# A change to a kernel

A Trainium2 kernel in raw Bass. Each change is traced through the code before it is run; then its result is given, and at the end why.

## The inputs

From the reference program:

~~~python
kernel_name = 'mk_adaln_d2_jaxref_r8_f45a03'
~~~

The reference program's inputs, by name, type and shape:

~~~text
L0_attn_data: float32 [1, 2048, 512]
L0_attn_mask: int32 [512, 512]
L0_attn_weight: float32 [512, 512]
L0_attn_bias: float32 [512]
L0_ffn_gate_w: float32 [1376, 512]
L0_ffn_up_w: float32 [1376, 512]
L0_ffn_down_w: float32 [512, 1376]
L0_ffn_gate_a: float32 [16, 512]
L0_ffn_gate_b: float32 [1376, 16]
L0_ffn_up_a: float32 [16, 512]
L0_ffn_up_b: float32 [1376, 16]
L0_ffn_down_a: float32 [16, 1376]
L0_ffn_down_b: float32 [512, 16]
L0_c: float32 [1, 512]
L0_wmod: float32 [512, 3072]
L1_attn_W_in: float32 [2048, 512]
L1_attn_conv_w: float32 [1024, 4]
L1_attn_conv_b: float32 [1024]
L1_attn_W_x: float32 [64, 1024]
L1_attn_W_dt: float32 [1024, 32]
L1_attn_b_dt: float32 [1024]
L1_attn_A_log: float32 [1024, 16]
L1_attn_D: float32 [1024]
L1_attn_W_out: float32 [512, 1024]
L1_ffn_base_W: float32 [512, 512]
L1_ffn_router_W: float32 [8, 512]
L1_ffn_lora_A: float32 [8, 512, 16]
L1_ffn_lora_B: float32 [8, 16, 512]
L1_c: float32 [1, 512]
L1_wmod: float32 [512, 3072]
~~~

## The kernel

This version passes the check below. Parts that the changes do not touch are left out, as marked.

~~~python
from contextlib import ExitStack
from concourse import mybir
F32 = mybir.dt.float32
F16 = mybir.dt.float16
I32 = mybir.dt.int32
U32 = mybir.dt.uint32
ALU = mybir.AluOpType
ACT = mybir.ActivationFunctionType
X = mybir.AxisListType.X
P = 128
T = 2048
D = 512
# ... lines 13 to 18 left out
CH = 256
TT = CH // P
NCH = T // CH
DI = 1024
# ... lines 23 to 31 left out
DG = 4
NDG = KI // DG
AHEAD = 4
STEPS = NDG * NS
# ... lines 36 to 65 left out
def value(k, per, j):
    return k * per + (j + 1)
def build(nc, A, out):
    with ExitStack() as ctx:
# ... lines 70 to 90 left out
        b_in = sb("b_in", [P, KI])
# ... lines 92 to 100 left out
        W = {"wi_h": wi_h, "wi_l": wi_l, "wo": wo, "ba_h": ba_h, "ba_l": ba_l, "lb": lb,
             "wx": wx, "ra_h": ra_h, "ra_l": ra_l, "ident": ident, "mhalf": mhalf,
             "epsilon": epsilon, "sel": sel, "rows": rows, "b_in": b_in, "silu_c": silu_c, "h_h": h_h, "h_l": h_l, "x2": x2,
# ... lines 104 to 125 left out
def products(pe, out, left, right, first=True, last=True):
# ... lines 127 to 132 left out
def layer_0(nc, A, x2_dram, W, c, sb, ps, sems):
# ... lines 134 to 176 left out
    S = sems("x_loaded xb_done stats_done aggr_done veps_done rstd_done norm_done hT_done t_mm t_hi t_lo "
             "lin_mm o_used x1_done x1r_done gu_mm sil_done hid_done hid_hi hid_lo down_mm x2_done "
             "wm_loaded wm_used st_loaded st_pre st_hi st_used prep_step prep_sum prep_mm prep_read "
             "cvec_loaded act_begun dve_begun wmod_0 wmod_1 wmod_2 wmod_used mod_done stage_0 stage_1 stage_2 stage_3 stage_4 stage_5 "
             "stage_pre stage_hi stage_lo stage_lo_p lora_loaded lora_hi lora_split lora_mm d_loaded "
             "mask_mm bias_loaded nmr0_done", c)
# ... lines 183 to 226 left out
    def _(sp):
# ... lines 228 to 268 left out
        sp.dma_start(W["ga_bias"][:], A["bias"].to_broadcast([P, D])).then_inc(S["bias_loaded"], 16)
# ... lines 270 to 293 left out
        def prep(k):
# ... lines 295 to 313 left out
            if k == 6:
                sp.wait_ge(S["st_used"], 9)
                sp.dma_start(stage[32:34, 0:DI], A["conv_row"].to_broadcast([2, DI])).then_inc(S["st_loaded"], 16)
        def chunk(k):
            sp.wait_ge(S["t_mm"], value(k, 4, 3))
# ... lines 319 to 323 left out
        def store(k):
            sp.wait_ge(S["x2_done"], value(k, TT, 1))
# ... lines 326 to 348 left out
    def _(pe):
# ... lines 350 to 423 left out
        def prep(k):
# ... lines 425 to 430 left out
            for t, src in enumerate(srcs):
                dst = ps_t[:, t].rearrange("p k q -> p (k q)")[:, 0:src.shape[-1]]
                pe.matmul(dst, all_one[:].to_broadcast([P, P]), src, start=True, stop=True).then_inc(S["prep_mm"], 1)
# ... lines 434 to 491 left out
    def _(act):
# ... lines 493 to 508 left out
        def silu(k, m):
            rows = hid_rows(m)
            act.wait_ge(S["gu_mm"], value(k, KH, m))
# ... lines 512 to 589 left out
    def _(pool):
# ... lines 591 to 603 left out
        def add_bias(n):
            pool.wait_ge(S["x_loaded"], n * 16 + 16)
            pool.wait_ge(S["x1_done"], n * TT)
            nc.gpsimd.tensor_tensor(xb[:], xa[:], W["ga_bias"][:].unsqueeze(1).to_broadcast([P, TT, D]), ALU.add)\
              .then_inc(S["xb_done"], 1)
        def inv_std(e):
            pool.wait_ge(S["aggr_done"], e * TT + TT)
            nc.gpsimd.tensor_tensor(veps[:], mv[:, :, 1], W["epsilon"][:], ALU.add).then_inc(S["veps_done"], 1)
            pool.wait_ge(S["veps_done"], e + 1)
            nc.gpsimd.tensor_tensor(rstd[:], veps[:], W["mhalf"][:, 0:TT], ALU.pow).then_inc(S["rstd_done"], 1)
        def hidden_low(k, m):
            rows = hid_rows(m)
            pool.wait_ge(S["hid_hi"], value(k, KH, m))
# ... lines 617 to 622 left out
            pool.sem_inc(W["met"], 1)
# ... lines 624 to 645 left out
    def _(dve):
# ... lines 647 to 654 left out
                dve.sem_inc(W["met"], 1)
# ... lines 656 to 666 left out
        def hidden(k, m):
            rows = hid_rows(m)
            dve.wait_ge(S["sil_done"], value(k, KH, m))
# ... lines 670 to 672 left out
        def add_linear(n, first):
            for t in range(TT):
# ... lines 675 to 682 left out
                nc.vector.tensor_tensor(x1[:, t], scaled[:], xb[:, t], ALU.add).then_inc(S["x1_done"], 1)
                dve.wait_ge(S["x1_done"], n * TT + (t + 1))
        def add_swiglu(k, t, last):
# ... lines 686 to 690 left out
            nc.vector.scalar_tensor_tensor(x1r[:, t], scaled[:], 1.0, x1r[:, t], ALU.mult, ALU.add,
                                           accum_out=W["x2_sum"][:, at:at + 1]).then_inc(S["x2_done"], 1)
            dve.wait_ge(S["x2_done"], value(k, TT, t))
# ... lines 694 to 698 left out
        def weighted_sum(dst, parts, cols):
            op = nc.vector.tensor_scalar(dst, parts[0], cols[0], None, ALU.mult)
            for part, col in zip(parts[1:], cols[1:]):
                stepped(op)
                op = nc.vector.scalar_tensor_tensor(dst, part, col, dst, ALU.mult, ALU.add)
# ... lines 704 to 709 left out
        def diagonal(dst, src):
            stepped(nc.vector.tensor_tensor(picked, src, W["ident"][:].unsqueeze(1).to_broadcast([P, KD, P]), ALU.mult))
            stepped(nc.vector.tensor_reduce(dst, picked, X, ALU.add))
        def adaln(m, t):
# ... lines 714 to 722 left out
            else:
                dst = (shift1, scale1)[m % 3][:, m // 3]
                diagonal(dst, ps_t[:, t])
                if m % 3:
                    stepped(nc.vector.tensor_scalar(dst, dst, 1.0, WS, ALU.add, ALU.mult))
# ... lines 728 to 731 left out
        def win_bias(j):
            if j == 0:
                op = nc.vector.tensor_scalar(bsum[:], stage[:], shift1[:, 0, j:j + 1], None, ALU.mult)
            else:
                op = nc.vector.scalar_tensor_tensor(bsum[:], stage[:], shift1[:, 0, j:j + 1], bsum[:], ALU.mult, ALU.add)
# ... lines 737 to 740 left out
        def wout(a):
            dve.wait_ge(S["st_loaded"], 16 * (5 + a))
            stepped(nc.vector.tensor_tensor(W["wo"][:, 4 * a:4 * a + 4], stage[:].rearrange("p (k n) -> p k n", n=D),
                                            gate1[:].unsqueeze(1).to_broadcast([P, 4, D]), ALU.mult))
            dve.sem_inc(S["st_used"], 1)
        def in_bias():
            for t in range(TT):
                reads[0] += 1
                dve.wait_ge(S["prep_mm"], reads[0])
                diagonal(W["b_in"][:, t * KD:(t + 1) * KD], ps_t[:, t])
# ... lines 751 to 760 left out
        def base_times():
            dve.wait_ge(S["st_loaded"], 16 * 7)
            v = stage[:].rearrange("p (k n) -> p k n", n=D)
            nc.vector.tensor_tensor(v, v, gate1[:].unsqueeze(1).to_broadcast([P, KD, D]), ALU.mult).then_inc(S["st_pre"], 1)
# ... lines 765 to 838 left out
        def adaln_0(i):
# ... lines 840 to 849 left out
            else:
                dst = (W["shift0"], W["scale0"])[m % 3][:, m // 3]
                stepped(nc.vector.tensor_scalar(dst, src[:, 0:KD], 1.0 if m % 3 else 0.0, None, ALU.add))
# ... lines 853 to 856 left out
        def add_lora(n):
# ... lines 858 to 860 left out
            nc.vector.scalar_tensor_tensor(st, st, WS, ps_lora[:, 0:HID], ALU.mult, ALU.add).then_inc(S["stage_pre"], 1)
# ... lines 862 to 865 left out
        def add_down_lora(q):
# ... lines 867 to 870 left out
            nc.vector.scalar_tensor_tensor(st, st, WS, ps_o[0:rows, 0:len(tiles)].rearrange("p t n -> p (t n)"), ALU.mult, ALU.add)\
# ... lines 872 to 878 left out
        nc.vector.tensor_copy(silu_cb, W["silu_c"][:, 0, :].unsqueeze(2).to_broadcast([P, KD, P])).then_inc(S["dve_begun"], 1)
# ... lines 880 to 887 left out
        nc.vector.tensor_reduce(mask_sum, early[0].bitcast(I32).rearrange("p (b w) -> p b w", w=32), X, ALU.add).then_inc(S["dve_begun"], 1)
# ... lines 889 to 896 left out
        nc.vector.scalar_tensor_tensor(blocks, blocks, WS, mask_on.unsqueeze(2).to_broadcast([P, KD * NB, 32]), ALU.mult, ALU.mult)\
# ... lines 898 to 909 left out
        nc.vector.tensor_tensor(xb[:], xb[:], W["ga_bias"][:].unsqueeze(1).to_broadcast([P, TT, D]), ALU.add).then_inc(S["xb_done"], 1)
# ... lines 911 to 954 left out
def layer_1(nc, A, x2_dram, bt_dram, out, W, c, sb, ps, sems):
# ... lines 956 to 960 left out
    w_dt = sb("w_dt", [P, DI], F32, c)
# ... lines 962 to 973 left out
    tsb = sb("tsb", [P, CH], F32, c)
    b_all = sb("b_all", [P, NS, CH], F32, c)
    c_all = sb("c_all", [P, KC, CH], F32, c)
    ab = sb("ab", [P, KI, CH], F32, c)
    relu = sb("relu", [P, DG, CH], F32, c)
    dt = sb("dt", [P, KI, CH], F32, c)
    dtu = sb("dtu", [P, DG, CH], F32, c)
    sg = sb("sg", [P, KI, CH], F32, c)
    dbu = sb("dbu", [P, AHEAD, DG, CH], F32, c)
    h = sb("h", [P, RING, DG, CH], F32, c)
    carry = sb("carry", [P, STEPS, DG], F32, c)
    decay0 = sb("decay0", [P, KI, NS], F32, c)
    fold = sb("fold", [P, STEPS, DG], F32, c)
# ... lines 987 to 1004 left out
    top = sb("top", [P, TT, 8], F32, c)
# ... lines 1006 to 1015 left out
    ps_h = ps("ps_h", [P, TT, D], c)
    ps_m = ps("ps_m", [P, 2, D], c)
    ps_s = ps("ps_s", [P, D], c)
    ps_o = ps("ps_o1", [P, D], c)
    S = sems("w1_loaded begun made diag_more aneg_done "
# ... lines 1021 to 1024 left out
             "du_done dt_mm dt_abs dt_exp dt_ln dt_done dtu_done c_done "
             "exp_half b0_done dbu_done decay0_done fold_done scan_half carry_done hT_done hT_used joined init_done hc_done hc_used c_in "
# ... lines 1027 to 1029 left out
    b_in = (S["b_0"], S["b_1"], S["b_2"], S["b_3"])
# ... lines 1031 to 1042 left out
        return (i * ADDS + add_of_step(s)) * TT + (t + 1)
    def joined_at(i, g, t):
        return (i * NDG + g) * TT + (t + 1)
    def on_pool(s):
        return s % NS < KC
    def use_of_step(s):
        return (s // NS) * (NS - KC + 1) + s % NS - KC + 1
    def use_of_join(g):
        return g * (NS - KC + 1)
    def on_pool_before(i, s):
        return i * (NDG * KC) + (s // NS) * KC + s % NS
    def half_at(i, s, half):
        return (i * STEPS + s) * 2 + (half + 1)
    def x_bank(m, first=False):
        if first:
            return (ps_m[:, 0], ps_m[:, 1], ps_s, ps_h[:, 0], ps_h[:, 1])[m % 5][:, 0:CH]
        return ps_m[:, m % 3, 0:CH] if m % 3 < 2 else ps_s[:, 0:CH]
    def on_dve(m):
# ... lines 1061 to 1067 stand in the diff
            return (ps_o, ps_s)[m - 2][:, 0:CH]
        return ps_m[:, m // 2 % 2, m % 2 * CH:(m % 2 + 1) * CH]
    def gate_pair(m):
        return ps_m[:, m // 2 % 2].rearrange("p (k t) -> p k t", k=2)
    def base_bank(t):
        return ps_s if t else ps_o
    def mid_bank(n):
        return ps_s[:, 0:TT * P] if n is None else ps_m[:, 0, 0:TT * P]
    def wx_bank(first):
        return (ps_o if first else ps_m[:, 1])[0:RDT + 2 * NS, 0:CH]
    def t3_bank(t):
        return ps_m[:, 0] if t else ps_s[:]
    def turned_at(i, use, t):
        return (i * USES + use) * TT + (t + 1)
    block = c.enter_context(nc.Block())
    @block.sync
    def _(sp):
        sp.dma_start(a_neg[:], A["A_log"]).then_inc(S["w1_loaded"], 16)
        sp.wait_ge(S["pad_done"], 1)
        sp.dma_start(w_dt[0:RDT, :], A["W_dt"]).then_inc(S["w1_loaded"], 16)
        sp.dma_start(w_dt[ONE_ROW:ONE_ROW + 1, :], A["b_dt"]).then_inc(S["w1_loaded"], 16)
        def load_xa(n):
            sp.dma_start(xa[:], x2_v[n]).then_inc(S["xa_loaded"], 16)
        def spread_b(n, first):
            sp.wait_ge(S["tsb_done"], n + 1)
            sp.dma_start(bt_dram[n].rearrange("a (s t) -> (a s) t", s=NS + KC), tsb[RDT:RDT + NS + KC, :]).then_inc(S["bt_stored"], 16)
            sp.wait_ge(S["bt_stored"], n * 16 + 16)
            for q in range(4):
                if not first:
                    sp.wait_ge(S["dbu_done"], (n - 1) * STEPS + (NS + BQ * q + BQ))
                sp.dma_start(b_all[:, BQ * q:BQ * q + BQ, :],
                             bt_dram[n][:, BQ * q * CH:(BQ * q + BQ) * CH].to_broadcast([P, BQ * CH])
                             .rearrange("p (s t) -> p s t", s=BQ)).then_inc(b_in[q], 16)
                if q == 0:
                    if not first:
                        sp.wait_ge(S["hc_done"], n * (NDG * KC))
                    sp.dma_start(c_all[:], bt_dram[n][:, NS * CH:].to_broadcast([P, KC * CH])
# ... lines 1105 to 1120 left out
        def store(p):
            sp.wait_ge(S["out_done"], value(p, TT, 1))
# ... lines 1123 to 1139 left out
    def _(pe):
# ... lines 1141 to 1167 left out
        def x_tile(n, m, first):
# ... lines 1169 to 1177 left out
            else:
                if m % 3 == 2:
                    take_s(S["u_done"], value(n, KI, m))
# ... lines 1181 to 1185 left out
        def gate_tile(n, m, first=False):
            if first and m > 1:
                if m == 3:
                    take_s(S["gate_sg"], 4)
            elif m == 0:
                pe.wait_ge(S["u_done"], n * KI + (KI - 1))
            elif m == 2:
                pe.wait_ge(S["dt_abs"], n * KI + KI)
            elif m == 4:
                pe.wait_ge(S["dt_abs"], n * KI + KI - 2)
                if n > 1:
                    pe.wait_ge(S["mid_in"], n - 1)
            elif m == 6:
                pe.wait_ge(S["dt_abs"], n * KI + KI)
                pe.wait_ge(S["gate_sg"], n * KI + 4)
            cols = slice(DI + m * P, DI + (m + 1) * P)
            dst = gate_bank(m, first)
            products(pe, dst, [(W["wi_h"][:, k, cols], W["wi_l"][:, k, cols]) for k in range(KD)], h3, True, False)
            pe.matmul(dst, W["rows"][:, m * P:(m + 1) * P], W["sel"][:, 0:CH], start=False, stop=True).then_inc(S["gate_mm"], 1)
# ... lines 1205 to 1214 stand in the diff
            for k in range(KI):
                mm = pe.matmul(wx_bank(False), W["wx"][:, k], u[:, k, :], start=(k == 0), stop=(k == KI - 1))
            mm.then_inc(S["wx_mm"], 1)
        def wx_first(k):
            pe.wait_ge(S["u_done"], k + 1)
            mm = pe.matmul(wx_bank(True), W["wx"][:, k], u[:, k, :], start=(k == 0), stop=(k == KI - 1))
            if k == KI - 1:
                mm.then_inc(S["wx_mm"], 1)
        def turn_ss(n):
            take_s(S["ssn_done"], n * 2 + 2)
            pe.wait_ge(S["ss_in"], n + 1)
            pe.sem_inc(W["met"], 1)
            for t in range(TT):
                tr = pe.transpose(ps_s[:, t * 64:(t + 1) * 64], ss_t[:, t * P:(t + 1) * P], W["ident"][0:64, 0:64])
            tr.then_inc(S["ss_mm"], 1)
        def turn_tsb(n):
            take_s(S["b0_done"], n + 1)
            pe.sem_inc(W["met"], 1)
            for t in range(TT):
                pe.transpose(ps_s[0:RDT + NS + KC, t * P:(t + 1) * P], ssn[:, t, 0:RDT + NS + KC], W["ident"][:])
            pe.matmul(ps_s[:, CH:CH + NS], W["ident"][:, 0:1].to_broadcast([P, P]), ssn[:, 0, RDT:RDT + NS], start=True, stop=True)\
                .then_inc(S["tsb_mm"], 1)
        def convolve(n, m, first=False):
# ... lines 1238 to 1247 left out
        def init_acc(i, g):
            pe.wait_ge(S["du_done"], i * NDG + (g + 1))
            for t in range(TT):
                for j in range(DG):
                    tr = pe.matmul(ps_h[:, t, j * P:(j + 1) * P], ab[:, g * DG + j, t * P:(t + 1) * P], W["ident"][:], is_transpose=True,
                                   start=False, stop=False, skip_group_check=True)
            tr.then_inc(S["init_done"], 1)
        def add_h(i, s, first):
            begin, last = s % NS == 0, s % NS == KC - 1
            pe.wait_ge(S["hc_done"], on_pool_before(i, s) + 1)
            for t in range(TT):
                if begin and not (first and s == 0):
                    pe.wait_ge(S["hT_used"], added_at(i, s - 1, t) if s else added_at(i - 1, STEPS - 1, t))
                for j in range(DG):
                    tr = pe.matmul(ps_h[:, t, j * P:(j + 1) * P], h[:, s % RING, j, t * P:(t + 1) * P], W["ident"][:],
# ... lines 1263 to 1267 left out
        def turn_h(i, s):
            pe.wait_ge(S["scan_half"], half_at(i, s, 1))
            for t in range(TT):
# ... lines 1271 to 1274 left out
                for j in range(DG):
                    tr = pe.transpose(ps_h[:, t, j * P:(j + 1) * P], h[:, s % RING, j, t * P:(t + 1) * P], W["ident"][:])
                tr.then_inc(S["hT_done"], 1)
        def turn_y(i, m):
            take_s(S["y_done"], value(i, KI // 2, m // 2))
            if m % DG == 0:
                pe.wait_ge(S["hT_used"], added_at(i, NS - 1 if m == 0 else STEPS - 1, TT - 1))
# ... lines 1282 to 1285 left out
        def out_projection(p, q, first=False):
            t, part = q // 4, q % 4
            if t == 0:
                pe.wait_ge(S["y_done"], value(p, KI // 2, part))
            if q == 0 and not first:
                pe.wait_ge(S["out_done"], value(p - 1, TT, 0))
# ... lines 1292 to 1298 left out
        def out_projection_last(part, t):
            if part == 0 and t == 0:
                pe.wait_ge(S["gate_sg"], NCH * KI)
            if t == 0 or part > 1:
                pe.wait_ge(S["y_done"], value(LASTC, KI // 2, part))
            tok = slice(t * P, (t + 1) * P)
            for k in (2 * part, 2 * part + 1):
                mm = pe.matmul(ps_m[:, t], y[:, k, tok], W["wo"][:, k], start=(k == 0), stop=(k == KI - 1))
            if part == 3:
                mm.then_inc(S["wo_mm"], 1)
        def experts_last():
            for t in range(TT):
                tok = slice(t * P, (t + 1) * P)
                products(pe, ps_m[:, t], [(h4_h[:, k, tok], h4_l[:, k, tok]) for k in range(KD)],
                         [(W["ba_h"][:, k], W["ba_l"][:, k]) for k in range(KD)], True, False)
                pe.matmul(ps_m[:, t], W["sel"][:, 2 * CH:], W["rows"][:, 0:D], start=False, stop=False)
            turn_mid(LASTC, None)
            pe.wait_ge(S["mid_in"], NCH)
            for t in range(TT):
                pe.matmul(ps_m[:, t], mid_t[:, t], W["lb"][:], start=False, stop=True).then_inc(S["base_mm"], 1)
# ... lines 1319 to 1338 left out
        def experts(p, q):
# ... lines 1340 to 1343 left out
            if part == 0:
                if t == 0:
                    pe.wait_ge(S["rl_done"], p + 1)
                else:
                    take_s(S["out_done"], value(p, TT, 1))
# ... lines 1349 to 1352 left out
        def tokens(p, t):
# ... lines 1354 to 1359 left out
        def iteration(i, p, n, first, second):
            for s in range(STEPS):
# ... lines 1362 to 1430 left out
                if p is not None:
                    for q in (BASE_LAST if n is None else BASE_AT).get(s, ()):
                        experts(p, q)
                    for t in (TOK_LAST if n is None else TOK_AT).get(s, ()):
                        tokens(p, t)
# ... lines 1436 to 1476 left out
            dt_tile(0, m, True)
        gate_tile(0, 2, True)
        gate_tile(0, 3, True)
        iteration(0, None, 1, True, False)
        iteration(1, 0, 2, False, True)
        for i in range(2, LASTC):
            iteration(i, i - 1, i + 1, False, False)
        iteration(LASTC, LASTC - 1, None, False, False)
        for m in range(DG, KI, 2):
            turn_y(LASTC, m)
        for part, t in ((2, 0), (2, 1), (3, 0), (3, 1)):
            out_projection_last(part, t)
        for t in range(TT):
            turn_in(LASTC, t, ps_h[:, t], S["t4_mm"], S["norm_b"], True)
        router(LASTC, True)
        experts_last()
    @block.scalar
# ... lines 1494 to 1500 stand in the diff
            for half in range(2):
                if not (first and s == 0):
                    act.wait_ge(S["scan_half"], i * (2 * STEPS) + (2 * s + half - 1))
                if half:
                    if s:
                        keep_state(i, s - 1)
                    elif not first:
                        keep_state(i - 1, STEPS - 1)
                for j in (2 * half, 2 * half + 1):
# ... lines 1510 to 1515 stand in the diff
                act.wait_ge(S["scan_half"], i * (2 * STEPS) + 2 * (s - AHEAD + 2))
            nc.scalar.activation(dbu[:, s % AHEAD:s % AHEAD + 2, :, 0], fold[:, s:s + 2, :], ACT.Copy)
        def first_decay(n, g):
            act.wait_ge(S["dt_done"], n * 2 + (g + 1))
            for m in range(g * DG, (g + 1) * DG):
                op = nc.scalar.activation(decay0[:, m, :], a_neg[:, m, :], ACT.Exp, scale=dt[:, m, 0:1])
            op.then_inc(S["decay0_done"], 1)
# ... lines 1523 to 1533 stand in the diff
        def variance_b(p):
            act.wait_ge(S["x3_done"], p * TT + TT)
            nc.scalar.activation(nms_b[:], x3_sum[:], ACT.Copy, scale=-1.0 / (D * ROOT)).then_inc(S["nms_b"], 1)
            act.wait_ge(S["nms_b"], p + 1)
            act.wait_ge(S["base_mm"], p * TT)
            act.wait_ge(*((S["aggr_b"], p * TT) if p else (S["aggr_a"], TT)))
            for t in range(TT):
                nc.scalar.activation(squares_to[t], x3[:, t], ACT.Square, scale=1.0 / ROOT, bias=nms_b[:, t:t + 1],
                                     accum_out=var_b[:, t:t + 1]).then_inc(S["aggr_b"], 1)
        def normalise(n, src, ready, norm):
            act.wait_ge(ready, n + 1)
            for t in range(TT):
                nc.scalar.activation(xa[:, t], src[:, t], ACT.Identity, scale=rstd[:, t:t + 1], bias=nmr[:, t:t + 1])\
                  .then_inc(norm, 1)
        def low(done, t, mm, lo, dst, src):
            act.wait_ge(mm, done)
            nc.scalar.activation(dst[:, :, t * P:(t + 1) * P], src.rearrange("p (k q) -> p k q", k=KD), ACT.Copy)\
# ... lines 1551 to 1555 left out
        def x_in(n, m, first):
            act.wait_ge(S["x_mm"], value(n, KI, m))
# ... lines 1558 to 1562 left out
            bias = W["b_in"][:, m:m + 1]
# ... lines 1564 to 1568 left out
        def x_tanh(n, m, first):
            if not first:
                act.wait_ge(S["conv_pe"], value(n, KI, m))
# ... lines 1572 to 1578 left out
                act.wait_ge(S["gate_sg"], n * KI)
            nc.scalar.activation(th[:, m % 2], u[:, m] if first and on_dve(m) else x_bank(m, first), ACT.Tanh).then_inc(S["tanh_done"], 1)
        def gate_tanh(i, m):
            act.wait_ge(S["gate_mm"], value(i, KI, m + 1))
            if m == 0:
                act.wait_ge(S["u_done"], i * KI + KI)
            else:
                act.wait_ge(S["gate_sg"], i * KI + m)
            nc.scalar.activation(th[:], gate_pair(m), ACT.Tanh, scale=0.5 / WS).then_inc(S["gate_th"], 2)
        def gate_tanh_first(m):
            act.wait_ge(S["gate_mm"], value(0, KI, m))
            act.wait_ge(S["gate_sg"], 2)
            nc.scalar.activation(th[:, m % 2], gate_bank(m, True), ACT.Tanh, scale=0.5 / WS).then_inc(S["gate_th"], 1)
        def dt_abs(n, m, first=False):
            act.wait_ge(S["dt_mm"], n * KI + (m // 2 * 2 + 2))
            if not first and m == 0:
                act.wait_ge(S["init_done"], n * NDG - 1)
            if not first and m == DG:
# ... lines 1597 to 1605 stand in the diff
            act.wait_ge(S["dt_abs"], n * KI + (g + 1) * DG)
            nc.scalar.activation(ab[:, grp], ab[:, grp], ACT.Exp, scale=-1.0).then_inc(S["dt_exp"], 1)
        def dt_log(n, g):
            grp = slice(g * DG, (g + 1) * DG)
            act.wait_ge(S["dt_exp"], n * 2 + (g + 1))
            nc.scalar.activation(ab[:, grp], ab[:, grp], ACT.Ln, bias=1.0).then_inc(S["dt_ln"], 1)
        def d_u(n, g):
            act.wait_ge(S["dt_done"], n * 2 + (g + 1))
            for j in range(DG):
                m = g * DG + j
                op = nc.scalar.activation(ab[:, m], u[:, m], ACT.Copy, scale=d_vec[:, m:m + 1])
            op.then_inc(S["du_done"], 1)
        def ss_in(n, first=False):
            act.wait_ge(S["wx_mm"], n + 1)
            nc.scalar.activation(ss_t, wx_bank(first), ACT.Copy).then_inc(S["ss_in"], 1)
        def squares(n):
            act.wait_ge(S["ss_mm"], n + 1)
            wide = ps_s[:, 0:TT * 64].rearrange("p (t w) -> p t w", t=TT)
            nc.scalar.activation(ssn[:, :, 0:RDT], wide[:, :, 0:RDT], ACT.Square, scale=RDT ** -0.5).then_inc(S["sq_done"], 1)
            nc.scalar.activation(ssn[:, :, RDT:], wide[:, :, RDT:], ACT.Square, scale=NS ** -0.5).then_inc(S["sq_done"], 1)
        def tsb_in(n):
            act.wait_ge(S["tsb_mm"], n + 1)
            nc.scalar.activation(tsb[0:RDT + NS + KC, :], ps_s[0:RDT + NS + KC, 0:CH], ACT.Copy).then_inc(S["tsb_done"], 1)
# ... lines 1629 to 1633 left out
        def router_exp(p):
            act.wait_ge(S["top_done"], p * TT + TT)
            for t in range(TT):
                op = nc.scalar.activation(e2[:, t:t + 1], top[:, t, 0:1], ACT.Exp, scale=-1.0, bias=top[:, t, 1:2])
# ... lines 1638 to 1645 left out
                op = nc.scalar.activation(w12[:, 1, t:t + 1], e2[:, t:t + 1], ACT.Copy, scale=w12[:, 0, t:t + 1])
            op.then_inc(S["e2_done"], 1)
        def mid_in(p, n):
            act.wait_ge(S["mid_mm"], p + 1)
            nc.scalar.activation(mid_t[:].rearrange("p t w -> p (t w)"), mid_bank(n), ACT.Copy).then_inc(S["mid_in"], 1)
        def base_out(p, t):
            act.wait_ge(S["base_mm"], value(p, TT, t))
            nc.scalar.activation(x3[:, t], base_bank(t)[:], ACT.Copy, scale=1.0 / WS).then_inc(S["out_done"], 1)
        def keep_c(i, first):
            if not first:
                act.wait_ge(S["hT_used"], i * (ADDS * TT))
            act.wait_ge(S["ssn_done"], i * 2 + 2)
            nc.scalar.activation(c_cur[:], ssn[:, :, RDT + NS:], ACT.Copy).then_inc(S["c_done"], 1)
        def join_acc(i, g, first):
            if not first:
                act.wait_ge(S["y_mm"], (i - 1) * (KI // 2) + (g + 1) * (DG // 2))
            for t in range(TT):
# ... lines 1663 to 1670 stand in the diff
                keep_c(i, first)
            if p is not None and s == 9:
                variance_b(p)
# ... lines 1674 to 1680 stand in the diff
                gate_tanh_first(2)
                gate_tanh_first(3)
            if n is not None and s == 1:
                normalise(n - 1, xa, S["nmr_a"], S["norm_a"])
            if s == (2 if first else 0):
                d_u(i, 0)
            if s == 8:
                first_decay(i, 1)
            if s == 10:
                d_u(i, 1)
            if p is not None and s == 11:
                normalise(p, x3, S["nmr_b"], S["norm_b"])
            if s == (2 if first else 0):
                gate_tanh(i, 4)
            if s == (3 if first else 2):
                gate_tanh(i, 6)
            if n is not None:
# ... lines 1698 to 1720 left out
            if n is not None:
# ... lines 1722 to 1724 left out
                if s == 23:
                    nc.scalar.preload_act_table_set("natural_log_exp_and_others")
# ... lines 1727 to 1729 left out
                if s == 25:
                    dt_decay(n, 0)
                if s == 26:
                    dt_log(n, 0)
                if s == 28:
                    first_decay(n, 0)
                    dt_decay(n, 1)
                if s == 29:
                    dt_log(n, 1)
                    nc.scalar.preload_act_table_set("exp_and_others")
            if p is not None and n is None and s == 23:
                nc.scalar.preload_act_table_set("natural_log_exp_and_others")
# ... lines 1742 to 1747 left out
            if n is not None and s == 30:
                gate_tanh(n, 2)
            if p is not None and s == 31:
                base_out(p, 1)
        def iteration(i, p, n, first):
            for s in range(STEPS):
                exps(i, s, first)
                if s:
                    others(i, p, n, first, s - 1)
            others(i, p, n, first, STEPS - 1)
        nc.scalar.activation(nms_a[:], W["x2_sum"][:], ACT.Copy, scale=-1.0 / (D * ROOT)).then_inc(S["nms_a"], 1)
        nc.scalar.activation(ident_ws[:], W["ident"][:], ACT.Copy, scale=WS).then_inc(S["nms_a"], 1)
        nc.scalar.activation(minus[:], W["ident"][:], ACT.Copy, scale=-1.0).then_inc(S["nms_a"], 1)
        act.wait_ge(S["nms_a"], 1)
        act.wait_ge(S["begun"], 1)
        for m in range(KI + 1):
            if m < KI:
# ... lines 1765 to 1778 stand in the diff
        dt_log(0, 0)
        for m in range(DG, KI, 2):
            dt_abs(0, m, True)
        act.wait_ge(S["aneg_done"], 1)
        iteration(0, None, 1, True)
        iteration(1, 0, 2, False)
        for i in range(2, LASTC):
            iteration(i, i - 1, i + 1, False)
        iteration(LASTC, LASTC - 1, None, False)
        for t in range(TT):
            act.wait_ge(S["nmr_b"], NCH + t)
            nc.scalar.activation(xa[:, t], x3[:, t], ACT.Identity, scale=rstd[:, t:t + 1], bias=nmr[:, t:t + 1])\
              .then_inc(S["norm_b"], 1)
        for t in range(TT):
            high(LASTC * 4 + t + 1, t, S["t4_mm"], S["t4_hi"], h4_h, ps_h[:, t])
        router_in(LASTC)
        router_exp(LASTC)
        mid_in(LASTC, None)
    @block.gpsimd
    def _(pool):
        def db(i, s, first):
# ... lines 1800 to 1809 stand in the diff
            pool.wait_ge(S["decay0_done"], n * 2 + g)
            if n:
                pool.wait_ge(S["carry_done"], n * STEPS if g else (n - 1) * STEPS + NS)
            steps = slice(g * NS, (g + 1) * NS)
            old = decay0[:, g * DG:(g + 1) * DG, :]
            nc.gpsimd.tensor_tensor(old, old, carry[:, steps, :].rearrange("p n j -> p j n"), ALU.mult)\
              .then_inc(S["fold_done"], 1)
        def first_inputs(n, g):
            pool.wait_ge(S["dtu_done"], n * 2 + (g + 1))
            pool.wait_ge(S["b0_done"], n + 1)
            pool.sem_inc(W["met"], 1)
            steps = slice(g * NS, (g + 1) * NS)
            op = nc.gpsimd.tensor_tensor(fold[:, steps, :], dtu[:, :, 0].unsqueeze(1).to_broadcast([P, NS, DG]),
                                         b0[:].unsqueeze(2).to_broadcast([P, NS, DG]), ALU.mult)
            if n == 0 and g == 0:
                op.then_inc(S["fold_done"], 3)
                return
            op.then_inc(S["fold_done"], 1)
            pool.wait_ge(S["fold_done"], (n * 2 + g) * 3 + 2)
            nc.gpsimd.tensor_tensor(fold[:, steps, :], fold[:, steps, :], decay0[:, g * DG:(g + 1) * DG, :].rearrange("p j n -> p n j"), ALU.add)\
              .then_inc(S["fold_done"], 1)
        def weigh_h(i, s):
            if s == 0:
                pool.wait_ge(S["c_in"], i * 16 + 16)
            pool.wait_ge(S["carry_done"], i * STEPS + s + 1)
            nc.gpsimd.tensor_tensor(h[:, s % RING], h[:, s % RING], c_all[:, s % NS, :].unsqueeze(1).to_broadcast([P, DG, CH]),
                                    ALU.mult).then_inc(S["hc_done"], 1)
        def inv_std_last(t):
# ... lines 1838 to 1840 left out
            nc.gpsimd.tensor_tensor(veps[:, one], mv[:, t, 1:2], W["epsilon"][:, one], ALU.add).then_inc(S["inv_b"], 1)
# ... lines 1842 to 1847 left out
        def inv_std(n, aggr, var, nms, inv, nmr_done):
            pool.wait_ge(aggr, n * TT + TT)
            nc.gpsimd.tensor_tensor(veps[:], var[:], W["epsilon"][:], ALU.add).then_inc(inv, 1)
# ... lines 1851 to 1856 left out
        def inv_std_a(n):
            at = (n + 1) * TT
            inv_std(n, S["aggr_a"], var_a, nms_a[:, at:at + TT], S["inv_a"], S["nmr_a"])
        def inv_std_b(p):
            inv_std(p, S["aggr_b"], var_b, nms_b[:], S["inv_b"], S["nmr_b"])
        def rms_pow(n):
            pool.wait_ge(S["ms_done"], n * 2 + 2)
            pool.sem_inc(W["met"], 1)
            nc.gpsimd.tensor_scalar(mse[:], msq[:], RMS_EPS, None, ALU.add).then_inc(S["me_done"], 1)
# ... lines 1866 to 1868 left out
        def dt_add(n, g, first=False):
            pool.wait_ge(S["dt_ln"], n * 2 + (g + 1))
            if g and not first:
                pool.wait_ge(S["exp_half"], n * (2 * STEPS))
            grp = slice(g * DG, (g + 1) * DG)
            nc.gpsimd.tensor_tensor(dt[:, grp], relu[:] if g else dt[:, grp], ab[:, grp], ALU.add).then_inc(S["dt_done"], 1)
        def chosen(p):
            pool.wait_ge(S["top_at_done"], p * TT + TT)
            nc.gpsimd.tensor_copy(at[:], top_at[:, :, 0:2]).then_inc(S["weigh_step"], 1)
        def weigh(p):
            pool.wait_ge(S["weigh_step"], p * 6 + 1)
            pool.wait_ge(S["e2_done"], p * 4 + 4)
            pool.sem_inc(W["met"], 1)
            for t in range(TT):
                for b in range(2):
                    nc.gpsimd.tensor_scalar(wd[:, b, t], expert[:], at[:, t, b:b + 1], w12[:, b, t:t + 1],
                                            ALU.is_equal, ALU.mult).then_inc(S["weigh_step"], 1)
            pool.wait_ge(S["weigh_step"], p * 6 + 5)
            nc.gpsimd.tensor_tensor(wd[:, 0], wd[:, 0], wd[:, 1], ALU.add).then_inc(S["weigh_step"], 1)
            pool.wait_ge(S["weigh_step"], p * 6 + 6)
            nc.gpsimd.tensor_tensor(mid.rearrange("p t (e r) -> p t e r", e=NE),
                                    rl[:, :, NE:].rearrange("p t (e r) -> p t e r", e=NE),
                                    wd[:, 0].unsqueeze(3).to_broadcast([P, TT, NE, LORA]), ALU.mult).then_inc(S["mid_done"], 1)
        def dt_u(n, g):
            pool.wait_ge(S["dt_done"], n * 2 + (g + 1))
            grp = slice(g * DG, (g + 1) * DG)
# ... lines 1895 to 1902 stand in the diff
                dt_add(i, 1, first)
            if p is not None and s == 12:
                inv_std_b(p)
            if p is not None and s == RA_AT + 6:
                chosen(p)
            if p is not None and s == RA_AT + 9:
                weigh(p)
            if s == 12:
                old_state(i, 1)
            if s == NS - 1:
                dt_u(i, 1)
                first_inputs(i, 1)
            if n is not None and s == STEPS - 3:
                dt_add(n, 0)
            if n is not None and s == STEPS - 1:
                old_state(n, 0)
                dt_u(n, 0)
                first_inputs(n, 0)
        def iteration(i, p, n, first):
            for s in range(STEPS):
                db(i, s, first)
                if s >= AHEAD - 1 and on_pool(s - (AHEAD - 1)):
                    weigh_h(i, s - (AHEAD - 1))
                if n is not None and s == WX_AT + 5:
                    rms_pow(n)
                others(i, p, n, first, s)
        nc.gpsimd.memset(w_dt[:], 0.0).then_inc(S["pad_done"], 1)
        for m in (4, 6, 5, 7):
            for tap in range(TAPS):
# ... lines 1932 to 1937 stand in the diff
        iteration(1, 0, 2, False)
        for i in range(2, LASTC):
            iteration(i, i - 1, i + 1, False)
        iteration(LASTC, LASTC - 1, None, False)
        for t in range(TT):
            inv_std_last(t)
# ... lines 1944 to 1950 stand in the diff
                k = i if s >= RING else i - 1
                if old % NS == KC - 1:
                    dve.wait_ge(S["hT_done"], turned_at(k, use_of_join(old // NS), TT - 1))
                elif on_pool(old):
                    dve.wait_ge(S["hc_used"], k * (NDG * (KC - 1)) + (old // NS) * (KC - 1) + old % NS + 1)
                else:
                    dve.wait_ge(S["hT_done"], turned_at(k, use_of_step(old), TT - 1))
            for half in range(2):
                dve.wait_ge(S["exp_half"], half_at(i, s, half))
                two = slice(2 * half, 2 * half + 2)
                nc.vector.tensor_tensor_scan(h[:, s % RING, two].rearrange("p j t -> p (j t)"),
                                             ps_a[:, two].rearrange("p j t -> p (j t)"),
                                             dbu[:, s % AHEAD, two].rearrange("p j t -> p (j t)"),
                                             0.0, ALU.mult, ALU.add).then_inc(S["scan_half"], 1)
        def add_state(i, s):
            g, st, use = s // NS, s % NS, use_of_step(s)
            for t in range(TT):
# ... lines 1968 to 1974 left out
                op = nc.vector.scalar_tensor_tensor(part, ps_h[:, t], c_t, part, ALU.mult, ALU.add)
# ... lines 1976 to 1981 left out
        def make_u(n, m, first=False):
            dve.wait_ge(S["tanh_done"], value(n, KI, m))
            if m == DG and not first:
                dve.wait_ge(S["dtu_done"], n * 2)
            nc.vector.scalar_tensor_tensor(u[:, m], th[:, m % 2], 1.0, u[:, m] if first and on_dve(m) else x_bank(m, first), ALU.add, ALU.mult).then_inc(S["u_done"], 1)
        def convolve_first(m):
            dve.wait_ge(S["xw_done"], 3 * m + 3)
            done = MADE_CONV[m] - TAPS
            nc.vector.tensor_scalar(u[:, m], xw[:, 1, 0:CH], taps[:, m, 0:1], taps[:, m, TAPS:TAPS + 1], ALU.mult, ALU.add)\
              .then_inc(S["made"], 1)
            for tap in range(1, TAPS):
                dve.wait_ge(S["made"], done + tap)
                nc.vector.scalar_tensor_tensor(u[:, m], xw[:, 1, tap:tap + CH], taps[:, m, tap:tap + 1], u[:, m], ALU.mult, ALU.add)\
# ... lines 1995 to 1999 left out
        def make_sg(i, m):
            dve.wait_ge(S["gate_th"], value(i, KI, m + 1))
            if i:
                dve.wait_ge(S["y_done"], (i - 1) * (KI // 2) + (m // 2 + 1))
            nc.vector.scalar_tensor_tensor(sg[:, m:m + 2], th[:], 1.0, gate_pair(m), ALU.add, ALU.mult).then_inc(S["gate_sg"], 2)
        def make_sg_first(m):
            dve.wait_ge(S["gate_th"], value(0, KI, m))
            nc.vector.scalar_tensor_tensor(sg[:, m], th[:, m % 2], 1.0, gate_bank(m, True), ALU.add, ALU.mult).then_inc(S["gate_sg"], 1)
        def mean_squares(n):
            dve.wait_ge(S["sq_done"], n * 2 + 2)
            dve.sem_inc(W["met"], 1)
            nc.vector.tensor_reduce(msq[:, :, 0:1], ssn[:, :, 0:RDT].unsqueeze(2), X, ALU.add).then_inc(S["ms_done"], 1)
            nc.vector.tensor_reduce(msq[:, :, 1:3], ssn[:, :, RDT:].rearrange("p t (b s) -> p t b s", b=2), X, ALU.add)\
              .then_inc(S["ms_done"], 1)
        def rms_apply(n):
            dve.wait_ge(S["rms_done"], n + 1)
            wide = ps_s[:, 0:TT * 64].rearrange("p (t w) -> p t w", t=TT)
            nc.vector.tensor_tensor(ssn[:, :, 0:RDT], wide[:, :, 0:RDT], rms[:, :, 0:1].to_broadcast([P, TT, RDT]), ALU.mult)\
              .then_inc(S["ssn_done"], 1)
            for t in range(TT):
                op = nc.vector.tensor_tensor(ssn[:, t, RDT:].rearrange("p (b s) -> p b s", b=2),
                                             wide[:, t, RDT:].rearrange("p (b s) -> p b s", b=2),
                                             rms[:, t, 1:3].unsqueeze(2).to_broadcast([P, 2, NS]), ALU.mult)
            op.then_inc(S["ssn_done"], 1)
        def weigh_last():
# ... lines 2025 to 2028 left out
            dve.sem_inc(W["met"], 1)
            for t in range(TT):
                for b in range(2):
                    nc.vector.tensor_scalar(wd[:, b, t], expert[:], at[:, t, b:b + 1], None, ALU.is_equal).then_inc(S["weigh_step"], 1)
            dve.wait_ge(S["e2_done"], LASTC * 4 + 1)
            nc.vector.tensor_scalar(e2p[:], e2[:], 1.0, None, ALU.add).then_inc(S["weigh_step"], 1)
            dve.wait_ge(S["weigh_step"], done + 6)
            nc.vector.reciprocal(w12[:, 0], e2p[:]).then_inc(S["weigh_step"], 1)
            dve.wait_ge(S["weigh_step"], done + 7)
            nc.vector.tensor_tensor(w12[:, 1], w12[:, 0], e2[:], ALU.mult).then_inc(S["weigh_step"], 1)
            dve.wait_ge(S["weigh_step"], done + 8)
            nc.vector.tensor_tensor(wd[:], wd[:], w12[:].unsqueeze(3).to_broadcast([P, 2, TT, NE]), ALU.mult)\
              .then_inc(S["weigh_step"], 1)
            dve.wait_ge(S["weigh_step"], done + 9)
            nc.vector.tensor_tensor(wd[:, 0], wd[:, 0], wd[:, 1], ALU.add).then_inc(S["weigh_step"], 1)
            dve.wait_ge(S["weigh_step"], done + 10)
            nc.vector.tensor_tensor(mid.rearrange("p t (e r) -> p t e r", e=NE),
                                    rl[:, :, NE:].rearrange("p t (e r) -> p t e r", e=NE),
# ... lines 2047 to 2055 stand in the diff
                                           ALU.mult, ALU.mult).then_inc(S["y_done"], 1)
        def add_out_projection(p, t):
            dve.wait_ge(S["wo_mm"], value(p, TT, t))
            dve.wait_ge(S["x3_loaded"], p * 16 + 16)
            nc.vector.scalar_tensor_tensor(x3[:, t], ps_o[:], 1.0, x3[:, t], ALU.mult, ALU.add,
                                           accum_out=x3_sum[:, t:t + 1]).then_inc(S["x3_done"], 1)
        def choose(p):
            dve.wait_ge(S["rl_done"], p + 1)
            dve.sem_inc(W["met"], 1)
            for t in range(TT):
                nc.vector.max(top[:, t], rl[:, t, 0:NE]).then_inc(S["top_done"], 1)
            for t in range(TT):
                dve.wait_ge(S["top_done"], p * TT + (t + 1))
                dve.sem_inc(W["met"], 1)
                nc.vector.max_index(top_at[:, t], top[:, t], rl[:, t, 0:NE]).then_inc(S["top_at_done"], 1)
        def iteration(i, p, n, first, second):
# ... lines 2072 to 2077 stand in the diff
                    for m in at_slot(XT_AT, s, 4):
                        make_u(n, m)
                if s == JOIN_AT + 1:
                    dve.wait_ge(S["c_done"], i + 1)
                if st == JOIN_AT + 2:
                    add_state(i, s - 2)
                elif (st == 0 or st > JOIN_AT + 2) and not (first and s == 0):
                    add_state(i if s else i - 1, (s - 1) % STEPS)
                if p is not None:
                    for m in at_slot(YB_AT, s):
                        make_y(p, m)
                if first and s == 2:
                    make_sg_first(2)
                    make_sg_first(3)
                if s == (3 if first else 2):
                    make_sg(i, 4)
                if p is not None and s == 4:
                    add_out_projection(p, 0)
# ... lines 2096 to 2116 left out
        nc.vector.memset(tsb[0:ONE_ROW, :], 0.0).then_inc(S["begun"], 1)
        nc.vector.memset(tsb[ONE_ROW:, :], 1.0).then_inc(S["begun"], 1)
# ... lines 2119 to 2139 left out
        add_state(LASTC, STEPS - 1)
        for m in range(DG, KI, 2):
            make_y(LASTC, m)
        for t in range(TT):
            dve.wait_ge(S["wo_mm"], value(LASTC, TT, t))
            if t == 0:
                dve.wait_ge(S["x3_loaded"], NCH * 16)
            nc.vector.tensor_tensor(x3[:, t], ps_m[:, t], x3[:, t], ALU.add).then_inc(S["x3_done"], 1)
            dve.wait_ge(S["x3_done"], value(LASTC, TT, t))
            nc.vector.bn_stats(stats[:, t], x3[:, t]).then_inc(S["stats_b"], 1)
            dve.wait_ge(S["stats_b"], t + 1)
            dve.sem_inc(W["met"], 1)
            nc.vector.bn_aggr(mv[:, t], stats[:, t]).then_inc(S["aggr_b"], 1)
        for t in range(TT):
            low(LASTC, t, S["t4_hi"], S["t4_lo"], h4_h, h4_l, ps_h[:, t])
        choose(LASTC)
        weigh_last()
        for t in range(TT):
            dve.wait_ge(S["base_mm"], value(LASTC, TT, t))
            nc.vector.scalar_tensor_tensor(x3[:, t], ps_m[:, t], 1.0 / WS, x3[:, t], ALU.mult, ALU.add).then_inc(S["out_done"], 1)
# ... lines 2160 to 2163 left out
    I = {k: np.asarray(v) for k, v in inputs.items()}
# ... lines 2165 to 2209 left out
~~~

## The check

Each version is built for the chip and then run in the instruction-level simulator with its race detector on. The run must end, and the outputs must be finite and agree with the reference within bounds. A version can fail by a data race, a semaphore race, a deadlock, NaN or inf, wrong values, a read of memory that it has not written, or a refusal by the build. The simulator fills memory that was never written with NaN and refuses most reads of bytes that still belong to an earlier tile.

## Change 1, to the kernel above

~~~diff
--- before.py
+++ after.py
@@ -1061,7 +1061,9 @@
         return m % 2 == 1
     MADE_DIAG = {0: 4, 2: 8, 1: 16, 3: 24}
     MADE_CONV = {1: 12, 3: 20, 5: 28, 7: 32}
-    def dt_bank(m):
+    def dt_bank(m, first=False):
+        if first and m < DG:
+            return ps_h[:, m // 2, m % 2 * CH:(m % 2 + 1) * CH]
         return ps_m[:, m // 2 % 2, m % 2 * CH:(m % 2 + 1) * CH]
     def gate_bank(m, first):
         if first and m in (2, 3):
@@ -1205,10 +1207,11 @@
         def dt_tile(n, m, first=False):
             if m == 0:
                 pe.wait_ge(S["tsb_done"], n + 1)
+            if m == (DG if first else 0):
                 pe.wait_ge(S["gate_sg"], n * KI + 2)
-            if m > 2 and m % 2 == 0:
+            if m > 2 and m % 2 == 0 and not first:
                 pe.wait_ge(S["dt_abs"], n * KI + (m - 2))
-            pe.matmul(dt_bank(m), w_dt[:, m * P:(m + 1) * P], tsb[:], start=True, stop=True)\
+            pe.matmul(dt_bank(m, first), w_dt[:, m * P:(m + 1) * P], tsb[:], start=True, stop=True)\
                 .then_inc(S["dt_mm"], 1)
         def wx(n):
             pe.wait_ge(S["u_done"], n * KI + KI)
@@ -1494,7 +1497,7 @@
     def _(act):
         def exps(i, s, first):
             g, st = s // NS, s % NS
-            if s % 2 == 0:
+            if s % 2 == 0 and not (first and s == 0):
                 heads(i, s)
             if st == 0:
                 act.wait_ge(S["dt_done"], i * 2 + (g + 1))
@@ -1510,6 +1513,8 @@
                     m = g * DG + j
                     ex = nc.scalar.activation(ps_a[:, j, j % 2:], dt[:, m, j % 2:], ACT.Exp, scale=a_neg[:, m, st:st + 1])
                 ex.then_inc(S["exp_half"], 1)
+            if first and s == 0:
+                dt_decay(0, 1)
         def heads(i, s):
             act.wait_ge(S["fold_done"], (i * 2 + s // NS + 1) * 3)
             if i or s >= AHEAD:
@@ -1523,11 +1528,11 @@
         def keep_state(i, s):
             act.wait_ge(S["scan_half"], half_at(i, s, 1))
             nc.scalar.activation(carry[:, s, :], h[:, s % RING, :, CH - 1], ACT.Copy).then_inc(S["carry_done"], 1)
-        def variance_a(n):
+        def variance_a(n, tokens=range(TT)):
             act.wait_ge(S["xa_loaded"], n * 16)
             if n > 1:
                 act.wait_ge(S["dt_done"], n * 2 - 2)
-            for t in range(TT):
+            for t in tokens:
                 junk = relu[:, 2 * t:2 * t + 2].rearrange("p k t -> p (k t)") if n > 1 else squares_to[t]
                 nc.scalar.activation(junk, xa[:, t], ACT.Square, scale=1.0 / ROOT, bias=nms_a[:, n * TT + t:n * TT + t + 1],
                                      accum_out=var_a[:, t:t + 1]).then_inc(S["aggr_a"], 1)
@@ -1597,9 +1602,10 @@
                 act.wait_ge(S["aggr_a"], min(n + 1, LASTC) * TT)
                 act.wait_ge(S["init_done"], n * NDG)
                 act.wait_ge(S["dt_done"], n * 2)
-            two = ps_m[:, m // 2 % 2].rearrange("p (k t) -> p k t", k=2)
-            top = dt[:, m:m + 2] if m < DG else relu[:, m - DG:m - DG + 2]
-            nc.scalar.activation(top, two, ACT.Relu)
+            two = (ps_h if first and m < DG else ps_m)[:, m // 2 % 2].rearrange("p (k t) -> p k t", k=2)
+            if not (first and m < DG):
+                top = dt[:, m:m + 2] if m < DG else relu[:, m - DG:m - DG + 2]
+                nc.scalar.activation(top, two, ACT.Relu)
             nc.scalar.activation(ab[:, m:m + 2], two, ACT.Abs).then_inc(S["dt_abs"], 2)
         def dt_decay(n, g):
             grp = slice(g * DG, (g + 1) * DG)
@@ -1663,8 +1669,6 @@
                 act.wait_ge(S["hT_done"], turned_at(i, use_of_join(g), t))
                 nc.scalar.activation(acc[:, t, g * DG * P:(g + 1) * DG * P], ps_h[:, t], ACT.Copy).then_inc(S["joined"], 1)
         def others(i, p, n, first, s):
-            if first and s == 0:
-                variance_a(1)
             if n is not None and n < LASTC and s == RA_AT:
                 variance_a(n + 1)
             if s == 0:
@@ -1674,7 +1678,6 @@
             if s % NS == JOIN_AT:
                 join_acc(i, s // NS, first)
             if first and s == 0:
-                dt_decay(0, 1)
                 dt_log(0, 1)
             if first and s == 1:
                 nc.scalar.preload_act_table_set("exp_and_others")
@@ -1765,14 +1768,16 @@
                 x_in(0, m, True)
             if m:
                 x_tanh(0, m - 1, True)
+        variance_a(1, (0,))
         ss_in(0, True)
         squares(0)
         act.wait_ge(S["w1_loaded"], 16 * 3)
         nc.scalar.activation(a_neg[:], a_neg[:], ACT.Exp).then_inc(S["nms_a"], 1)
+        variance_a(1, (1,))
         gate_tanh(0, 0)
-        nc.scalar.preload_act_table_set("natural_log_exp_and_others")
         act.wait_ge(S["begun"], 6)
         tsb_in(0)
+        nc.scalar.preload_act_table_set("natural_log_exp_and_others")
         for m in range(0, DG, 2):
             dt_abs(0, m, True)
         dt_decay(0, 0)
@@ -1800,10 +1805,14 @@
             g, st = s // NS, s % NS
             if st % BQ == 0 and g == 0:
                 pool.wait_ge(b_in[st // BQ], i * 16 + 16)
+            if first and s < 2:
+                return
             if st == 0:
                 pool.wait_ge(S["dtu_done"], i * 2 + (g + 1))
             if not (first and s < AHEAD):
                 pool.wait_ge(S["scan_half"], i * (2 * STEPS) + 2 * (s - AHEAD + 1))
+            if first and s == 3:
+                pool.wait_ge(S["dbu_done"], 3)
             nc.gpsimd.tensor_tensor(dbu[:, s % AHEAD, :, 1:], dtu[:, :, 1:],
                                     b_all[:, st, 1:].unsqueeze(1).to_broadcast([P, DG, CH - 1]), ALU.mult).then_inc(S["dbu_done"], 1)
         def old_state(n, g):
@@ -1895,8 +1904,6 @@
             pool.wait_ge(S["dbu_done"], (n * 2 + g) * NS)
             nc.gpsimd.tensor_tensor(dtu[:], dt[:, grp], u[:, grp], ALU.mult).then_inc(S["dtu_done"], 1)
         def others(i, p, n, first, s):
-            if first and s == 3:
-                inv_std_a(0)
             if n is not None and n < LASTC and s == RA_AT + 7:
                 inv_std_a(n)
             if s == 7:
@@ -1932,6 +1939,7 @@
                 nc.gpsimd.tensor_scalar(diag_t[:, m, tap], W["ident"][:], taps[:, m, tap:tap + 1], None, ALU.mult)\
                   .then_inc(S["diag_more"], 1)
         rms_pow(0)
+        inv_std_a(0)
         pool.wait_ge(S["begun"], 6)
         first_inputs(0, 0)
         iteration(0, None, 1, True)
@@ -1944,7 +1952,7 @@
     @block.vector
     def _(dve):
         def scans(i, s, first):
-            dve.wait_ge(S["dbu_done"], value(i, STEPS, s))
+            dve.wait_ge(S["dbu_done"], 3 if first and s == 1 else value(i, STEPS, s))
             if not (first and s < RING):
                 dve.wait_ge(S["carry_done"], i * STEPS + (s - RING + 1))
                 old = (s - RING) % STEPS
@@ -2047,9 +2055,16 @@
                                     wd[:, 0].unsqueeze(3).to_broadcast([P, TT, NE, LORA]), ALU.mult).then_inc(S["mid_done"], 1)
         def first_dt():
             dve.wait_ge(S["dt_ln"], 1)
-            nc.vector.tensor_tensor(dt[:, 0:DG], dt[:, 0:DG], ab[:, 0:DG], ALU.add).then_inc(S["dt_done"], 1)
+            nc.vector.scalar_tensor_tensor(dt[:, 0:DG], ps_h[:].rearrange("p b (k t) -> p (b k) t", k=2), 0.0, ab[:, 0:DG],
+                                           ALU.max, ALU.add).then_inc(S["dt_done"], 1)
             dve.wait_ge(S["dt_done"], 1)
             nc.vector.tensor_tensor(dtu[:], dt[:, 0:DG], u[:, 0:DG], ALU.mult).then_inc(S["dtu_done"], 1)
+            dve.wait_ge(S["dtu_done"], 1)
+            dve.wait_ge(b_in[0], 16)
+            first_db(0)
+        def first_db(s):
+            nc.vector.tensor_tensor(dbu[:, s], dtu[:], b_all[:, s].unsqueeze(1).to_broadcast([P, DG, CH]), ALU.mult)\
+              .then_inc(S["dbu_done"], 1)
         def make_y(i, m):
             dve.wait_ge(S["y_mm"], value(i, KI // 2, m // 2))
             nc.vector.scalar_tensor_tensor(y[:, m:m + 2], ps_s[:].rearrange("p (k q) -> p k q", k=2), 0.5 / WS, sg[:, m:m + 2],
@@ -2072,6 +2087,8 @@
             for s in range(STEPS):
                 scans(i, s, first)
                 st = s % NS
+                if s == 0 and first:
+                    first_db(1)
                 if s == 0 and not first:
                     make_sg(i, 2)
                 if n is not None:
~~~

### Trace

1. Hunks in order.
   - `dt_bank(m, first)`: first-chunk tiles 0..3 go to `ps_h` banks 0 and 1.
   - `dt_tile`: the `gate_sg` wait moves to m == 4 for the first chunk, and the `dt_abs` wait goes.
   - `exps`: `heads(0, 0)` is skipped, and `dt_decay(0, 1)` is placed after step 0.
   - `variance_a` takes a token list.
   - `dt_abs` reads `ps_h` for m < 4 and drops that Relu.
   - ScalarE `others` loses `variance_a(1)` and `dt_decay(0, 1)`; the prologue gains two `variance_a` calls and a later table preload.
   - Pool `db` returns for s < 2 and waits `dbu_done` 3 at s == 3; `inv_std_a(0)` moves before `first_inputs(0, 0)`.
   - VectorE `scans` waits 3 at s == 1; `first_dt` reads `ps_h`; `first_db(0)` and `first_db(1)` write `dbu` and increment `dbu_done`.

2. `ps_h` as a new home. Could it still hold convolution data? `x_bank(m, True)` puts m = 3 and m = 4 in `ps_h` banks 0 and 1. `dt_tile(0, 0)` waits `tsb_done` 1, which follows `tsb_mm`, then `ss_mm`, then `wx_mm`. The last `wx_first` waits `u_done` 8, so both x tiles have been consumed. Closed. The next printed user is `add_h(0, 0)`, which waits `hc_done` 1. That follows `carry_done` 1, `scan_half` 2 and `exp_half` 2; `exps(0, 0)` waits `dt_done` 1, and that is incremented by the VectorE instruction reading `ps_h`. The overwrite is ordered.

3. Bank conflicts inside the prologue. Tiles 0,1 fill bank 0 and tiles 2,3 fill bank 1. `dt_abs(0, 0)` waits `dt_mm` 2 and reads bank 0 while TensorE writes bank 1. `dt_abs(0, 2)` waits 4. Tiles 4,5 use `ps_m` bank 0, where gate tiles 0,1 sat; the m == DG branch waits `gate_sg` 2. Tiles 6,7 use `ps_m` bank 1, last x tile 6, finished by `u_done` 8. The dropped `dt_abs` waits guarded a reuse that no longer exists.

4. New `first_dt` operands. `ps_h` is [128, 2, 512]; `p b (k t) -> p (b k) t` gives [128, 4, 256], matching `ab[:, 0:DG]`. There is one PSUM tensor input, which the Trainium skill allows for VectorE, and an SBUF output. max(x, 0) + ab equals the former Relu plus add. `dt_ln` 1 follows the Abs reads of both banks on ScalarE. It closes, in value as well.

5. Moved ScalarE work. `dt_decay(0, 1)` waits `dt_abs` 8, supplied by the prologue, and precedes `dt_log(0, 1)`, which waits `dt_exp` 2. `variance_a(1, (0,))` and `(1,)` wait `xa_loaded` 16 and read `nms_a` columns 2 and 3, covered by the earlier `nms_a` wait. Increments of `aggr_a` remain two. Where SP issues that load and what `squares_to` aliases are in left-out lines, so nothing is concluded from them.

6. Pool's `inv_std_a(0)`. It waits `aggr_a` 2, given by ScalarE before `tsb_in`. `rms_pow(0)` before it waits `ms_done` 2 from VectorE's `mean_squares(0)`, which waits for `squares(0)`, also early. No cycle appears in the printed waits. Its result is first used by `normalise(0, ...)` at s == 1.

7. Skipped heads. `heads(0, 0)` wrote column 0 of `dbu` slots 0 and 1. `first_db` writes all CH columns of those slots from `dtu` and `b_all`, so column 0 is provided. `heads(0, 2)` still covers slots 2 and 3.

8. Pool's early return skips the `st == 0` wait on `dtu_done`. Does s = 2 then read `dtu` unguarded? `first_inputs(0, 0)` on the same queue waits `dtu_done` 1, and the `b_in[0]` wait stands above the return. The reads are guarded.

9. Counts on `dbu_done`. VectorE gives two (`first_db(0)`, `first_db(1)`) and Pool gives one at s = 2. Pool's s = 3 is held by `pool.wait_ge(S["dbu_done"], 3)`. So only three increments exist until all three are done, and the wait of 3 at `scans(0, 1)` is met only by all of them. `scans(0, 2)` also waits 3; `scans(0, 3)` waits 4. `dt_u(0, 1)` waits 16, which is 2 + 14. These close.

10. One wait remains: `scans(0, 0)` uses `value(0, STEPS, 0)` = 1. Must the first increment be the one from `first_db(0)`? VectorE increments `dtu_done` to 1, waits on it, waits `b_in[0]` 16, then issues `first_db(0)`. Pool is released by the same `dtu_done` 1, runs `first_inputs(0, 0)` (which increments `fold_done` by 3 and returns), passes `b_in[0]` 16, returns at s = 0 and s = 1, and reaches s = 2.

11. What holds Pool at s = 2? The `scan_half` wait is skipped because `first and s < AHEAD`. The new wait applies only to s == 3. `others` at s = 0 and 1 has no printed work for the first iteration, and `weigh_h` starts at s >= 3. Nothing there depends on `first_db(0)`. Pool's s = 2 increment is therefore concurrent with `first_db(0)`, and either can raise `dbu_done` from 0 to 1.

12. Could another wait of `scans(0, 0)` cover it? `exp_half` comes from ScalarE's `exps(0, 0)`, which waits `dt_done` 1 and no longer calls `heads`. It carries no ordering from `first_db(0)`. VectorE's own queue order does not suffice: the Trainium skill on VectorE says that its drain does not make a same-engine read after a write safe and a semaphore is needed. The only semaphore between the write of `dbu[:, 0]` and the scan's read is this ambiguous one.

13. Timing. `first_db(0)` covers 1024 elements on VectorE. Pool first does `first_inputs` and then 1020 elements at its slower two-input rate, so in a usual run VectorE increments first and values would be right. The ambiguity is one of ordering, which a race detector looks for.

14. Weighing. The PSUM relocation, the counts from s = 1 on and the arithmetic close. The open fault is the `dbu_done` >= 1 wait of `scans(0, 0)`, which either VectorE's or Pool's unordered increment can meet. The data race on `dbu[:, 0]` would be its consequence, so the semaphore race ranks first. The left-out SP order leaves a smaller doubt about a deadlock. The forecast is a semaphore race.

Verdict before the run: it fails with a semaphore race (chance of passing: 27 in 100).

### Result

The version failed with a semaphore race.

~~~text
SemaphoreRace: DVE (I-17619) waits for semaphore $220 dbu_done >= 1, which can be met by DVE (I-17617) (incremented it to 1) and also by Pool (I-16375) (incremented it to 2): on hardware the wait may pass after either.
~~~

## Trying a fix

Steps 10 to 12 found it: in the message, DVE I-17617 is `first_db(0)` raising `dbu_done` to 1, Pool I-16375 is `db` at s = 2 raising it to 2, and DVE I-17619 waits in `scans(0, 0)`. Pool's increment must follow the first one.

~~~diff
--- before.py
+++ after.py
@@ -1812,4 +1812,6 @@
             if not (first and s < AHEAD):
                 pool.wait_ge(S["scan_half"], i * (2 * STEPS) + 2 * (s - AHEAD + 1))
+            if first and s == 2:
+                pool.wait_ge(S["dbu_done"], 1)
             if first and s == 3:
                 pool.wait_ge(S["dbu_done"], 3)
~~~

With Pool's s = 2 held until `first_db(0)` completes, only that write can supply count 1, and `first_db(1)` stands behind the wait of `scans(0, 0)`. The totals stay the same. `first_db(0)` needs only `dtu_done` 1 and `b_in[0]` 16, so no printed cycle arises. The remaining risk is a second fault in the moved ScalarE work, whose `squares_to` buffer and SP load order are left out. Chance of passing: 80 in 100.

The patched version passed the check.

The run confirms that the count of 1 now comes from `first_db(0)` alone and that no deadlock or second fault follows in the simulator; the patched version was not run on a chip. The patch cures the fault and keeps every line of the change. It gives up the overlap of Pool's s = 2 product with `first_db(0)`. A semaphore of its own for the two VectorE products would also serve, if `scans(0, 0)` and `scans(0, 1)` waited on it for those products and the counts of `dbu_done` were lowered by the two increments that it no longer gets. The printed lines show no second place to mend.

## Why change 1 failed

Where all increments are of 1, as on `dbu_done`, a wait for at least a count names its producer only if any increment that it does not count is ordered after the wait, or after the increments that it counts. Before the change Pool made every first-chunk product of `dbu`, so `dbu_done` rose in the order of one queue and a count of 1 could only mean slot 0. The change gave the semaphore a second producer and ordered the two only at s == 3.

A chip could be harmed. If Pool counted first, the scan could start on `dbu[:, 0]` before the writes of `first_db(0)` are visible; the Trainium skill's VectorE page says the drain does not make such a read safe. That order was not run; the simulated order had VectorE first.

The trace in hindsight. Steps 10 to 12 decided it, and they hold; the order that step 13 expected is the one simulated. Recounted: two VectorE increments and one Pool increment make 3, and 2 + 14 make the 16 that `dt_u(0, 1)` waits for. Step 5 left the SP order of the `xa` load and the aliasing of `squares_to` open because those lines are left out. The pass of the patched version settles in the simulator the deadlock doubt that step 14 kept, since the patch only adds a wait. No second fault was named.

To carry over. When one semaphore's increments are split between two engines, check for each wait value, the first included, that every increment which the wait does not count is ordered after the wait or after the increments that it counts.
